# A change to a kernel

A Trainium2 kernel in raw Bass. Each change is traced through the code before it is run; then its result is given, and at the end why.

## The inputs

From the reference program:

~~~python
kernel_name = 'mk_conv_attn_hybrid_d2_conv_nhwc256_r2_672dbb'
~~~

The reference program's inputs, by name, type and shape:

~~~text
x: float32 [4, 32, 32, 128]
L0_conv_v_w: float32 [128, 256]
L0_conv_v_b: float32 [256]
L0_conv_qd_w: float32 [128, 144]
L0_conv_qd_b: float32 [144]
L0_conv_qs_w: float32 [128, 72]
L0_conv_qw_w: float32 [128, 72]
L0_conv_qw_b: float32 [72]
L0_conv_out_w: float32 [256, 128]
L0_conv_out_b: float32 [128]
L0_conv_prior: float32 [1, 1, 1, 1, 9, 2]
L0_conv_dscale: float32 [1, 1, 1, 8, 1, 1]
L1_attn_W_x: float32 [256, 128]
L1_attn_b_x: float32 [256]
L1_attn_W_slice: float32 [32, 32]
L1_attn_b_slice: float32 [32]
L1_attn_W_temp: float32 [1, 32]
L1_attn_b_temp: float32 [1]
L1_attn_W_out: float32 [128, 256]
L1_attn_b_out: float32 [128]
L1_ffn_Wr: float32 [128, 8]
L1_ffn_br: float32 [8]
L1_ffn_ln_g: float32 [8, 128]
L1_ffn_ln_b: float32 [8, 128]
L1_ffn_W1: float32 [8, 128, 512]
L1_ffn_b1: float32 [8, 512]
L1_ffn_W2: float32 [8, 512, 128]
L1_ffn_b2: float32 [8, 128]
~~~

## The kernel

This version passes the check below. Parts that the changes do not touch are left out, as marked.

~~~python
from contextlib import ExitStack
from collections import namedtuple
import concourse.bass as bass
from concourse import mybir
F32 = mybir.dt.float32
I32 = mybir.dt.int32
U32 = mybir.dt.uint32
ALU = mybir.AluOpType
ACT = mybir.ActivationFunctionType
AX = mybir.AxisListType.X
P = 128
B, HH, WW, C = 4, 32, 32, 128
N = HH * WW
NT = N // P
TILES = B * NT
G, GC, K = 8, 32, 9
# ... lines 17 to 23 left out
SET_TILES = NI * NA
# ... lines 25 to 34 left out
QN = SET_TILES * G * K
COLUMN_STEPS = NT + (SET_TILES - NT) // 2
TURN_STEPS = G // 2
MAX_SCALE = 6.0
GN_GROUP = 4
HG, S, DH = 4, 32, 32
LOG_NEG_LOG_EPS = 2.625792
EPS = 1e-5
E, HID = 8, 512
HJ = HID // P
EJ = E * HJ
TOP = 2
ROWS = TOP * NT + E - 1
TURNS = (ROWS + 3) // 4
CHUNKS = (0, 8, 16, ROWS)
RING = 4
GROUP_SLOTS = PARTS * len(CHUNK_SETS)
SLOTS = G * GROUP_SLOTS
LAST = IMAGES_GROUPS * GROUP_SLOTS
ALL_CHUNKS = LAST // PARTS
PREP_SLOTS = 22
# ... lines 56 to 65 stand in the diff
TURN_SLOT, JOIN_SLOT = 10, 12
PE_STEPS = {9: ("turn_tn",), 11: ("temps",), 16: ("logits0",), 17: ("logits1",), 18: ("logits2",), 19: ("logits3",),
# ... lines 68 to 91 stand in the diff
LATE_WIDE = 8
LATE_LOADS = {1: (4,), 2: (5,), 3: (6,), 4: (7, 8, 9, 10, 11), 7: (12, 13), **{i: (i + 6,) for i in range(8, ROWS - 6)}}
# ... lines 94 to 99 stand in the diff
conv_consts weights_turned ffn_turned turned_copied ln_cols_copied setup_done weights_joined joined_copied
biases_joined own_wait
x_transposed x_copied out_bias_added gn_chain channel_stats group_mean spread group_var group_std normalised
differenced columns_summed columns_biased values_copied sigmoid_done position_chain edges_taken edge_chain
weights_ready
rows_turned rows_copied values_stored rows_stored
rows_even rows_odd values_even values_odd
x_away x_within x_ready y_away y_within y_ready a_summed a_taken a_lifted out_summed out_copied
projected half_projected half_added conv_added
ln_chain ln_stats ln_std ln_recip tile_normalised tn_turned tnT_copied
temps_summed scale_chain rtemp_ready bout_added logits_summed logits_biased logits_done
max_chain max_done exp_done norm_chain scale_done e_turned e_copied diagonal_made slice_sums sums_copied
eid_summed bdE_done M_summed M_copied
attn_out attn_added en_chain en_stats1 en_std1 en_stats2 en_std2 en_ready
# ... lines 114 to 120 stand in the diff
"""
def lifted(n):
    slot = n % SLOTS
    return slot % 2 == 1 and (n < SLOTS or 8 < slot < 56)
LIFTED = [0]
for _n in range(LAST):
    LIFTED.append(LIFTED[-1] + lifted(_n))
def prep_steps(table, slot):
    return [(b, step) for b in range(1, B) for when, step in table if PREP_SLOTS * (b - 1) + when == slot]
def turn_of(b, slot):
    slots = TURN_ROWS_SLOTS if b < B - 1 else LAST_TURN_SLOTS
    return [q for q in range(TURNS) if slots[q] == slot]
def tile_slots(b):
    return LATE_TILE_SLOTS if b == LATE else TILE_SLOTS
LATE_HIDDEN_BANKS = (6, 6, 3, 6, 6, 6, 6, 6) + (5, 6) * 8
LATE_EXPERT_BANKS = (7, 2, 1, 7, 7, 7, 7, 7) + (0, 7) * 8
def tiles_before(banks, i):
    return max([j + 1 for j in range(i) if banks[j] == banks[i]], default=0)
def gelu_of(b, slot):
    slots = LATE_GELU_SLOTS if b == LATE else TILE_SLOTS
# ... lines 141 to 143 left out
def pick_slot(b):
    return LATE_PICK_SLOT if b == LATE else PICK_SLOT
def add_slot(b):
    return LATE_ADD_SLOT if b == LATE else ADD_SLOT
def works(b, slot):
    return [(image, at) for image, at in ((b - 2, slot + SLOTS), (b - 1, slot)) if image >= 0]
def tail_works(slot):
    return [(B - 1, slot + TAIL_FIRST), (LATE, slot + SLOTS)]
def last_of(table, slot):
    return [step for when, step in table if when < slot][-1:]
def share_of(slot, first, slots, count):
    at = slot - first
    return range(count * at // slots, count * (at + 1) // slots) if 0 <= at < slots else range(0)
def conv_attn_moe(nc, t_in, out):
    x_d = t_in["x"].rearrange("b h w c -> (b h w) c").rearrange("(b t p) c -> b p t c", t=NT, p=P)
    out_d = out.rearrange("b h w c -> (b h w) c").rearrange("(b t p) c -> b p t c", t=NT, p=P)
    with ExitStack() as ctx:
# ... lines 161 to 172 left out
        token_dram = nc.dram_tensor("token_rows", [TOP * N + ROWS * P, C], F32, kind="Internal").ap()
        values_dram = nc.dram_tensor("group_values", [B, G, N, GC], F32, kind="Internal").ap()
# ... lines 175 to 179 left out
        wv = sb("wv", [C, G * GC])
        qbias = sb("qbias", [P, COLS])
        vbias = sb("vbias", [P, G * GC])
        prior_b = sb("prior_b", [P, K, 2])
        dscale_b = sb("dscale_b", [P, G])
        outw = sb("outw", [P, G, C])
# ... lines 186 to 204 left out
        picked = sb("picked", [P, TOP * NT, C])
# ... lines 206 to 216 left out
        earlier = sb("earlier", [P, P])
# ... lines 218 to 221 left out
        vd = sb("vd", [P, 2, GRID, GC])
# ... lines 223 to 228 left out
        at = [0]
# ... lines 230 to 236 left out
        v_flat = part(NT * G * GC)
# ... lines 238 to 261 left out
        at[0] = 0
        tn_tok = part(NT * C).rearrange("p (t c) -> p t c", t=NT)
        tnT = part(N)
# ... lines 265 to 275 left out
        at[0] = 0
# ... lines 277 to 280 left out
        row_marks = part(TOP * NT * E).rearrange("p (c t e) -> p c t e", c=TOP, e=E)
# ... lines 282 to 285 left out
        at[0] = REGION - ROWS * C - ROWS * P - 2 * HID
# ... lines 287 to 292 left out
        last_xn = y_flat[:, 2 * N:2 * N + TOP * NT * (C + 1)].rearrange("p (m c) -> p m c", c=C + 1)
        numbers = y_flat[:, 2 * N + TOP * NT * (C + 1):2 * N + TOP * NT * (C + 1) + 4 * (TOP * NT + ROWS)]            .rearrange("p (w n) -> p w n", w=4)
# ... lines 295 to 298 left out
        tail_ring = tuple(buffer.rearrange("p (w n) -> p w n", w=2) for buffer in (
# ... lines 300 to 308 left out
        def turned_rows(b, i):
            return xsT[:, i, :] if b < B - 1 else last_xsT[:, i, :]
# ... lines 311 to 332 left out
        chosen = sb("chosen", [P, TOP, NT, E])
# ... lines 334 to 338 left out
        row_f32 = sb("row_f32", [P, TOP * NT])
        row_no = sb("row_no", [P, 2, TOP * NT], U32)
# ... lines 341 to 343 left out
        scale_col = sb("scale_col", [P, 2, ROWS])
        shift_col = sb("shift_col", [P, 2, ROWS])
        b1_col = sb("b1_col", [P, 2, ROWS, HJ])
        g_w = sb("g_w", [P, 2, TOP, NT])
# ... lines 348 to 354 left out
        ps = ctx.enter_context(nc.psum_tensor("ps", [P, 8, 512], F32))
# ... lines 356 to 369 left out
        def hidden_bank(b, i):
            return LATE_HIDDEN_BANKS[i] if b == LATE else 6 if b < LATE else i % 4
        def expert_bank(b, i):
            return LATE_EXPERT_BANKS[i] if b == LATE else 7 if b < LATE else 4 + i % 2
# ... lines 374 to 377 left out
        def ring_part(b, i, w):
            if b == B - 1:
                return tail_ring[i % RING][:, w, :]
            if b == LATE and i >= LATE_WIDE:
# ... lines 382 to 384 left out
        def ring_done(b, i):
            if b == LATE and i >= LATE_WIDE:
# ... lines 387 to 390 left out
                return ring_loaded[r], LATE * len(range(r, ROWS, RING)) + LATE_WIDE // RING + use + 1
            return ring_loaded[i % RING], b * len(range(i % RING, ROWS, RING)) + i // RING + 1
        tiles_loaded = (s.tiles_loaded_0, s.tiles_loaded_1, s.tiles_loaded_2)
# ... lines 394 to 419 left out
        def own_wait(eng):
            eng.sem_inc(s.own_wait, 1)
        block = ctx.enter_context(nc.Block())
        loads = {"conv": 0, "rest": 0}
        @block.sync
        def _(sp):
            def load(dst, src, which="rest"):
                loads[which] += 1
                sp.dma_start(dst, src).then_inc(s.weights_loaded if which == "rest" else s.conv_weights_loaded, 16)
            def bc(ap, n, rows=P):
                return ap.rearrange("(o n) -> o n", o=1).broadcast_to([rows, n])
            def load_conv_weights():
                nk = G * K
                load(wd_raw, t_in["L0_conv_qd_w"], "conv")
                load(wq[:, 2 * nk:3 * nk], t_in["L0_conv_qs_w"], "conv")
                load(wq[:, 3 * nk:4 * nk], t_in["L0_conv_qw_w"], "conv")
                load(wv[:, :], t_in["L0_conv_v_w"], "conv")
                load(bd_raw, bc(t_in["L0_conv_qd_b"], 2 * nk), "conv")
                load(prior_b[:, :, :].rearrange("p k d -> p (k d)"),
                     bc(t_in["L0_conv_prior"].rearrange("a b c d k x -> (a b c d k x)"), 2 * K), "conv")
# ... lines 440 to 451 stand in the diff
                    load(ws_raw[h * S:(h + 1) * S, :].rearrange("p (j d) -> p j d", j=HG),
                         t_in["L1_attn_W_slice"].rearrange("g (o d) -> g o d", o=1).broadcast_to([S, HG, DH]))
                load(lng, t_in["L1_ffn_ln_g"])
                load(lnb, t_in["L1_ffn_ln_b"])
                load(b1_raw, t_in["L1_ffn_b1"].rearrange("e (j p) -> (e j) p", p=P))
                load(boutb_b[:, :], bc(t_in["L1_attn_b_out"], C))
                load(bx_b[:, :], bc(t_in["L1_attn_b_x"], 256))
                with nc.allow_non_contiguous_dma(reason="bias columns of a few hundred numbers"):
                    load(bx_col[:, :], t_in["L1_attn_b_x"].rearrange("(h p) -> p h", p=P))
                    for h in range(HG):
                        load(bslice_raw[h * S:(h + 1) * S, :], t_in["L1_attn_b_slice"].rearrange("(p o) -> p o", o=1))
                        load(wt_col[h * S:(h + 1) * S, :], t_in["L1_attn_W_temp"].rearrange("o p -> p o"))
                load(btemp_col[:, :], bc(t_in["L1_attn_b_temp"], 1))
                load(wr[:, :], t_in["L1_ffn_Wr"])
                load(br_b[:, :], bc(t_in["L1_ffn_br"], E))
                for j in range(NT // 4):
                    load(b2[32 * j:32 * j + E, :], t_in["L1_ffn_b2"])
                sp.wait_ge(s.sort_consts, 5)
                sp.dma_start(sorted_dram.rearrange("(i p) c -> p i c", p=P),
                             zeros[:, 0:C].rearrange("p (o c) -> p o c", o=1).broadcast_to([P, ROWS, C]))\
# ... lines 472 to 475 left out
            def store_values(b):
                sp.wait_ge(s.columns_biased, COLUMN_STEPS * b + 1)
                sp.wait_ge(s.values_copied, (NT - 1) * (b + 1))
                for g in range(G):
                    sp.dma_start(values_dram[b][g].rearrange("(t p) c -> p t c", p=P),
                                 v_sb[:, :, g * GC:(g + 1) * GC]).then_inc(s.values_stored, 16)
# ... lines 482 to 504 left out
            def store_image(b):
                sp.wait_ge(s.rows_added, TOP * NT * (b + 1))
                sp.dma_start(out_d[b], image(b)).then_inc(s.image_stored, 16)
            def load_choices():
                sp.wait_ge(s.rows_scattered, 16 * ROWS)
                sp.wait_ge(s.rows_added, TOP * NT * (B - 1))
                both = picked[:, :, :].rearrange("p (k t) c -> p k t c", k=TOP)
                rows = token_dram[0:TOP * N, :].rearrange("(k t p) c -> p k t c", k=TOP, p=P)
                for h in range(2):
                    half = slice(h * NT // 2, (h + 1) * NT // 2)
                    for c in range(TOP):
                        sp.dma_start(both[:, c, half, :], rows[:, c, half, :]).then_inc(choices_loaded[h], 16)
                for h in range(2):
                    half = slice(h * NT // 2, (h + 1) * NT // 2)
                    sp.wait_ge(s.rows_added, TOP * NT * (B - 1) + TOP * NT // 2 * (h + 1))
                    sp.dma_start(out_d[B - 1][:, half, :], image(B - 1)[:, half, :]).then_inc(s.image_stored, 16)
            def load_weights(b, i):
# ... lines 522 to 524 left out
                if b == LATE and i >= LATE_WIDE:
# ... lines 526 to 534 left out
                sp.dma_start(ring_part(b, i, 0), t_in["L1_ffn_W1"][bass.ds(e, 1), :, :].rearrange("e d h -> d (e h)"))\
                  .then_inc(loaded, 16)
                sp.dma_start(ring_part(b, i, 1).rearrange("p (j d) -> p j d", j=HJ),
                             t_in["L1_ffn_W2"][bass.ds(e, 1), :, :].rearrange("e (j p) d -> p (e j) d", p=P))\
                  .then_inc(loaded, 16)
            def load_experts():
                sp.wait_ge(s.out_summed, IMAGES_GROUPS)
                for e in range(E):
                    sp.dma_start(resident[:, e, 0, :], t_in["L1_ffn_W1"][e]).then_inc(s.experts_resident, 16)
                    sp.dma_start(resident[:, e, 1, :].rearrange("p (j d) -> p j d", j=HJ),
                                 t_in["L1_ffn_W2"][e].rearrange("(j p) d -> p j d", p=P))\
                      .then_inc(s.experts_resident, 16)
            def load_rows(b):
                sp.wait_ge(s.rows_sorted, 16 * TOP * NT * (b + 1))
# ... lines 549 to 555 left out
            def store_rows_out(b, q):
                sp.wait_ge(s.expert_copied, ROWS * b + CHUNKS[q + 1])
                if b:
                    sp.wait_ge(s.rows_picked, 16 * TOP * NT * b)
                sp.dma_start(expert_dram.rearrange("(i p) c -> p i c", p=P)[:, CHUNKS[q]:CHUNKS[q + 1], :],
                             row_chunk(b, q)).then_inc(s.expert_stored, 16)
            def weights_after(b, i):
                if b == LATE:
                    return LATE_LOADS.get(i, ())
                return (i - 1 + RING,) if i and i - 1 + RING < ROWS else ()
            def work(b, slot):
# ... lines 567 to 578 left out
                if b < B - 1 and slot == (LATE_LAST_SLOT if b == LATE else LAST_SLOT):
                    store_image(b)
            def side(b, slot):
                if b == 0:
                    for image_no, step in prep_steps(SP_PREP, slot):
                        if step == 11:
                            store_values(image_no)
                        else:
                            store_rows(image_no)
                for b_, at in (works(b, slot) if b < B else tail_works(slot)):
                    work(b_, at)
# ... lines 590 to 611 left out
        def _(pl):
# ... lines 613 to 678 left out
            def number_tokens():
                pl.wait_ge(s.a_summed, LAST)
                pl.iota(counted, pattern=[[P, TOP * NT + ROWS]], base=1, channel_multiplier=1).then_inc(s.number_chain, 1)
# ... lines 682 to 684 left out
                pl.tensor_copy(last_xn[:, :, C], unowned[:, 0:TOP * NT]).then_inc(s.tokens_numbered, 1)
            def scatter_rows(i):
                if i in CHUNKS[0:3]:
                    pl.wait_ge(s.places_found, CHUNKS.index(i) + 1)
                pl.wait_ge(s.expert_copied, ROWS * (B - 1) + i + 1)
                pl.indirect_dma_start(token_dram,
                                      bass.IndirectOffsetOnAxis(ap=place_no[:, i:i + 1], axis=0),
                                      last_rows[:, i, 0:C], None).then_inc(s.rows_scattered, 16)
            def pick_rows(b, m):
                if m == 0:
                    pl.wait_ge(s.expert_stored, 16 * 3 * (b + 1))
                    if b:
                        pl.wait_ge(s.rows_added, TOP * NT * b)
                pl.indirect_dma_start(picked[:, m, :], None, expert_dram,
                                      bass.IndirectOffsetOnAxis(ap=row_no[:, b % 2, m:m + 1], axis=0))\
                  .then_inc(s.rows_picked, 16)
            def side(b, slot):
                for b_, at in (works(b, slot) if b < B else tail_works(slot)):
                    for m in share_of(at, SORT_SLOT, SORT_SLOTS, TOP * NT):
                        sort_rows(b_, m)
                    if b_ == B - 1:
                        for i in tile_of(b_, at):
# ... lines 707 to 713 stand in the diff
                if first == 0:
                    wait_rows(pl, ig)
                if ch >= DEPTH:
                    pl.wait_ge(s.a_summed, PARTS * (ch - DEPTH + 1))
                pl.tensor_tensor(ysb[:, ch % DEPTH, 0:sets, NU - 1, :],
                                 rows_of(ig)[:, 1, first:first + sets].rearrange("p (s o) -> p s o", o=1)
                                 .broadcast_to([P, sets, GRID]),
                                 count[:, :].rearrange("p (o q) -> p o q", o=1).broadcast_to([P, sets, GRID]),
                                 ALU.subtract).then_inc(s.y_away, 1)
            def weigh(ch):
                ig, first, sets = chunk_of(ch)
                pl.wait_ge(s.y_within, ch + 1)
                for u in range(NU):
                    pl.tensor_tensor(ysb[:, ch % DEPTH, 0:sets, u, :], ysb[:, ch % DEPTH, 0:sets, NU - 1, :],
                                     rows_of(ig)[:, 2 + u, first:first + sets].rearrange("p (s o) -> p s o", o=1)
                                     .broadcast_to([P, sets, GRID]), ALU.mult).then_inc(s.y_ready, 1)
            pl.wait_ge(s.small_constants, 2)
            y_distances(0)
            y_distances(1)
            weigh(0)
# ... lines 734 to 747 left out
        def _(pe):
            later_steps = [later for slot in range(SLOTS) for later in prep_steps(PE_PREP, slot)]
            def prepare(b, step):
# ... lines 751 to 769 left out
                elif step < TURN:
                    c = step - COLUMN
# ... lines 772 to 783 left out
                    if c < NT:
# ... lines 785 to 787 left out
                        pe.matmul(ps[:, bank + 1, 0:G * GC], xdiff[:, c * P:(c + 1) * P], wv[:, :],
# ... lines 789 to 847 left out
                                             skip_group_check=True)
                last.then_inc(s.a_summed, 1)
            def contract(ig):
                pe.wait_ge(values_loaded[ig % 2], 16 * 4 * (ig // 2 + 1))
                wait_taken(pe, GROUP_SLOTS * (ig + 1))
                xs = GRID // 4
                for k in range(xs):
                    for d in range(4):
                        for j in range(4):
                            rows, jc = slice(32 * j, 32 * j + 32), (j + d) % 4
                            x = jc * xs + k
                            last = pe.matmul(ps[32 * jc:32 * jc + 32, j, 0:NI * AM], vd[rows, ig % 2, x, :],
                                             asb[rows, x, :, :].rearrange("p i n -> p (i n)"),
                                             start=(k == 0), stop=(k == xs - 1), skip_group_check=True)
                last.then_inc(s.out_summed, 1)
            def project(ig):
                pe.wait_ge(s.out_copied, 4 * (ig + 1))
                for t in range(NT):
                    last = pe.matmul(pcol(project_bank(ig), t), osp[:, ig % 2, t // 4, t // 2 % 2, t % 2 * P:(t % 2 + 1) * P],
                                     outw[:, ig % G, :], start=True, stop=True)
                    if ig == IMAGES_GROUPS - 1 and t == NT // 2 - 1:
                        last.then_inc(s.half_projected, 1)
                last.then_inc(s.projected, 1)
            def wait_for_prepared(b, step):
                if step == 0:
                    pe.wait_ge(s.x_copied, b + 1)
                elif step == 2:
                    pe.wait_ge(s.spread, b + 1)
                elif step == 3:
                    pe.wait_ge(s.group_std, b + 1)
                elif step < TURN:
                    c = step - COLUMN
                    pe.wait_ge(s.columns_biased, COLUMN_STEPS * b + c + 1)
                    if c:
                        pe.wait_ge(s.values_copied, (NT - 1) * b + min(c, NT - 1))
                else:
                    pe.wait_ge(s.rows_copied, TURN_STEPS * b + step - TURN + 1)
            def wait_for_step(b, step):
                if step == "turn_tn":
                    pe.wait_ge(s.tnT_copied, b + 1)
                elif step == "temps":
                    pe.wait_ge(s.scale_chain, 2 * b + 1)
                elif step[:-1] == "logits":
                    pe.wait_ge(s.logits_done, 4 * b + int(step[-1]) + 1)
                elif step in ("turn_e0", "turn_e1"):
                    pe.wait_ge(s.e_copied, 2 * b + int(step[-1]) + 1)
# ... lines 894 to 906 left out
                    pe.wait_ge(s.slots_ready, b + 1)
                elif step == "turn_gate":
                    pe.wait_ge(s.gateT_copied, b + 1)
                else:
                    pe.wait_ge(s.b2_added, b + 1)
            def wait_for_banks(b, slot):
                if b == 0:
                    for image_no in range(1, B):
                        for step in last_of(PE_PREP, slot - PREP_SLOTS * (image_no - 1)):
                            wait_for_prepared(image_no, step)
                    if slot > TURN_SLOT:
                        pe.wait_ge(s.turned_copied, 2)
                        pe.wait_ge(s.ln_cols_copied, 4)
                    if slot > JOIN_SLOT:
                        pe.wait_ge(s.joined_copied, 2)
                        pe.wait_ge(s.biases_joined, 1)
                    return
                if b == 1:
                    pe.wait_ge(s.rows_copied, TURN_STEPS * B)
                for image_no, at in works(b, slot):
                    for step in last_of([(when, step) for when in PE_STEPS for step in PE_STEPS[when]], at):
# ... lines 928 to 933 stand in the diff
            def attend(b, step):
                woven = b < B - 1
                if step == "turn_tn":
                    pe.wait_ge(s.tile_normalised, b + 1)
                    pe.wait_ge(s.joined_copied, 2)
                    pe.wait_ge(s.biases_joined, 1)
                    if b and woven:
                        pe.wait_ge(s.hidden_ready, ROWS * b)
                        pe.wait_ge(s.expert_copied, ROWS * b)
                    for t in range(NT):
                        last = pe.transpose(pcol(bank_of(b, 0), t), tn_tok[:, t, :], ident[:, :])
                    last.then_inc(s.tn_turned, 1)
                elif step == "temps":
                    pe.wait_ge(s.tnT_copied, b + 1)
                    for i in range(4):
                        h, c = i // 2, i % 2
                        last = pe.matmul(ps[32 * i:32 * i + 32, bank_of(b, 3), :], wtc[:, h * DH:(h + 1) * DH],
                                         tnT[:, c * 512:(c + 1) * 512], start=True, stop=True)
                    last.then_inc(s.temps_summed, 1)
                elif step[:-1] == "logits":
# ... lines 954 to 961 left out
                    else:
                        pe.wait_ge(s.hidden_ready, ROWS * LATE + 3)
                        pe.wait_ge(s.expert_copied, ROWS * LATE + 1 + i)
                    bank = bank_of(b, 6 + i)
                    pe.matmul(ps[:, bank, :], wc[:, h * P:(h + 1) * P], tnT[:, c * 512:(c + 1) * 512],
# ... lines 967 to 1026 left out
                              start=False, stop=True, skip_group_check=True).then_inc(s.ranks_summed, 1)
                elif step == "turn_gate":
                    if woven:
                        pe.wait_ge(s.slots_ready, b + 1)
                    bank = bank_of(b, 18)
                    for t in range(NT):
                        rows, h = gate_strip(t)
                        last = pe.matmul(ps[rows, bank, h * P:(h + 1) * P], gate[:, t, :], ident[:, :], start=True, stop=True)
                    last.then_inc(s.gate_turned, 1)
                elif step == "b2":
                    pe.wait_ge(s.gateT_copied, b + 1)
                    pe.wait_ge(s.slots_ready, b + 1)
                    for t in (0, 4, 1, 5, 2, 6, 3, 7):
                        rows, h = gate_strip(t)
                        last = pe.matmul(pcol(bank_of(b, 19), t), gateT[rows, h, :], b2[rows, :], start=True, stop=True)
                    last.then_inc(s.b2_summed, 1)
            def turn_rows(b, q):
                pe.wait_ge(tiles_loaded[q // 2], 16 * (b + 1))
                pe.wait_ge(s.b2_added, b + 1)
                if q == 0 and b == B - 1:
                    pe.wait_ge(s.hidden_ready, ROWS * b)
# ... lines 1048 to 1053 stand in the diff
            def hidden(b, i):
                if b < B - 1:
# ... lines 1056 to 1067 stand in the diff
                    last = pe.matmul(ps[:, hidden_bank(b, i), j * P:(j + 1) * P], ring_part(b, i, 0)[:, j * P:(j + 1) * P],
                                     turned_rows(b, i), start=True, stop=True)
                last.then_inc(s.hidden_summed, 1)
            def finish(b, i):
                pe.wait_ge(s.hidden_ready, ROWS * b + i + 1)
                if b < B - 1:
                    free = tiles_before(LATE_EXPERT_BANKS, i) if b == LATE else i
                    if free:
                        pe.wait_ge(s.expert_copied, ROWS * b + free)
                elif i >= 2:
                    pe.wait_ge(s.expert_copied, ROWS * b + i - 1)
                for j in range(HJ):
                    last = pe.matmul(ps[:, expert_bank(b, i), 0:C], hT[:, i % 2, j, :],
                                     ring_part(b, i, 1)[:, j * P:(j + 1) * P], start=(j == 0), stop=(j == HJ - 1))
                last.then_inc(s.expert_summed, 1)
            def tile(b, i):
                if i < ROWS:
                    hidden(b, i)
                if i:
                    finish(b, i - 1)
            def work(b, slot):
                for step in PE_STEPS.get(slot, ()):
                    attend(b, step)
                for q in turn_of(b, slot):
# ... lines 1092 to 1094 left out
            def side(b, slot):
                if b == 0:
                    for image_no, step in prep_steps(PE_PREP, slot):
                        prepare(image_no, step)
# ... lines 1099 to 1102 left out
                for b_, at in (works(b, slot) if b < B else tail_works(slot)):
                    work(b_, at)
            pe.wait_ge(s.constants_made, 5)
            for _, step in PE_PREP:
# ... lines 1107 to 1146 left out
        def _(act):
            act.wait_ge(s.small_constants, 1)
            def prepare(b, step):
# ... lines 1150 to 1152 left out
                elif step == 3:
                    act.wait_ge(s.group_var, b + 1)
                    act.activation(gn_std[:, :], ps[:, 7, 0:1], ACT.Sqrt, bias=eps_col[:, :]).then_inc(s.group_std, 1)
                elif step < COLUMN + NT:
                    c = step - COLUMN
                    if c == 1 and b:
                        act.wait_ge(s.values_stored, 16 * G * b)
                    act.wait_ge(s.columns_summed, COLUMN_STEPS * b + c + 1)
                    act.activation(v_sb[:, c, :], ps[:, prep_bank(b, c) + 1, 0:G * GC], ACT.Copy)\
                       .then_inc(s.values_copied, 1)
                elif step == 27:
                    act.wait_ge(s.position_chain, 3 * b + 3)
                    places = q_flat[:, 0:2 * QN]
                    act.activation(places, places, ACT.Relu, bias=width_col[0:SETS, :], scale=-1.0)\
                       .then_inc(s.edges_taken, 1)
                elif step == SCALE:
                    act.wait_ge(s.columns_biased, COLUMN_STEPS * (b + 1))
                    scale = q_flat[:, 2 * QN:3 * QN]
                    act.activation(scale, scale, ACT.Sigmoid).then_inc(s.sigmoid_done, 1)
# ... lines 1172 to 1195 left out
            def x_edges(ch):
                act.wait_ge(s.x_away, ch + 1)
                away = xsb[:, ch % DEPTH, 0:chunk_of(ch)[2], NV - 1, :]
                act.activation(away, away, ACT.Relu, bias=1.0, scale=-1.0).then_inc(s.x_within, 1)
            def x_ramp(ch, v):
                act.wait_ge(s.x_within, ch + 1)
                sets = chunk_of(ch)[2]
                act.activation(xsb[:, ch % DEPTH, 0:sets, v, :], xsb[:, ch % DEPTH, 0:sets, NV - 1, :], ACT.Relu,
                               bias=pick[:, v:v + 1], scale=-1.0).then_inc(s.x_ready, 1)
# ... lines 1205 to 1221 left out
            def attend(b, step):
                if step == "std":
                    act.wait_ge(s.ln_stats, b + 1)
                    act.activation(f_sd[:, :], f_mv[:, :, 1], ACT.Sqrt, bias=eps_col[:, :]).then_inc(s.ln_std, 1)
                elif step == "tnT":
                    act.wait_ge(s.tn_turned, b + 1)
                    act.activation(tnT, two(bank_of(b, 0)), ACT.Copy).then_inc(s.tnT_copied, 1)
                elif step[:-1] == "logits":
# ... lines 1230 to 1234 left out
                    act.activation(own(b).eT[:, h, c * 512:(c + 1) * 512], ps[:, bank_of(b, 6 + i), :], ACT.Identity,
                                   bias=bslice_col[:, h:h + 1]).then_inc(s.logits_biased, 1)
                elif step == "warm":
                    act.activation(a_warm[:, :], eps_col[:, :], ACT.Exp)
                elif step in ("exp0", "exp1"):
                    soften(b, int(step[-1]))
                elif step in ("e0", "e1"):
# ... lines 1242 to 1250 left out
                elif step == "M":
                    act.wait_ge(s.M_summed, b + 1)
                    act.wait_ge(s.scale_done, b + 1)
                    for h in range(2):
                        act.activation(own(b).Msb[:, h, :], ps[:, bank_of(b, 13), h * P:(h + 1) * P], ACT.Copy,
                                       scale=a_sc[:, h:h + 1]).then_inc(s.M_copied, 1)
                elif step == "std1":
                    act.wait_ge(s.en_stats1, b + 1)
                    act.activation(f_sd[:, :], norms[:, :, 1], ACT.Sqrt, bias=eps_col[:, :]).then_inc(s.en_std1, 1)
                elif step == "std2":
                    act.wait_ge(s.en_stats2, b + 1)
                    act.activation(f_sd[:, :], norms[:, :, 3], ACT.Sqrt, bias=eps_col[:, :]).then_inc(s.en_std2, 1)
# ... lines 1263 to 1268 left out
                elif step == "xn":
                    if b == B - 1:
                        act.wait_ge(s.xn_ready, b + 1)
                        act.activation(last_xn[:, NT:2 * NT, 0:C], last_xn[:, 0:NT, 0:C], ACT.Copy)\
                           .then_inc(s.xn_copied, 1)
                elif step == "gateT":
                    bank = bank_of(b, 18)
                    act.wait_ge(s.gate_turned, b + 1)
                    act.wait_ge(s.xn_ready, b + 1)
                    act.activation(gateT, ps[:, bank, 0:4 * P].rearrange("p (h n) -> p h n", n=P), ACT.Copy)\
                       .then_inc(s.gateT_copied, 1)
            def soften(b, h):
                act.wait_ge(s.max_done, 2 * b + h + 1)
                act.activation(own(b).eT[:, h, :], own(b).eT[:, h, :], ACT.Exp, bias=a_nmax[:, h:h + 1],
                               accum_out=a_sum[:, h:h + 1]).then_inc(s.exp_done, 1)
            def gelu(b, i):
                act.wait_ge(s.hidden_summed, ROWS * b + i + 1)
                act.wait_ge(s.columns_ready, b + 1)
                if i >= 2:
                    act.wait_ge(s.expert_summed, ROWS * b + i - 1)
                for j in range(HJ):
# ... lines 1290 to 1298 stand in the diff
                if b == 0:
                    for image_no, step in prep_steps(ACT_PREP, slot):
                        prepare(image_no, step)
                    if slot == TURN_SLOT:
                        turn_weights()
                    if slot == JOIN_SLOT:
                        join_weights()
                for b_, at in (works(b, slot) if b < B else tail_works(slot)):
                    work(b_, at)
            for _, step in ACT_PREP:
                if step < TURN + 2 or step == SCALE:
                    prepare(0, step)
            act.wait_ge(s.small_constants, 7)
            for ch in range(2):
                x_edges(ch)
                for v in range(NV):
                    x_ramp(ch, v)
                prepare(0, TURN + 2 + ch)
            for n in range(LAST):
                ch, part_no = n // PARTS, n % PARTS
                side(n // SLOTS, n % SLOTS)
# ... lines 1320 to 1334 left out
        def _(dve):
# ... lines 1336 to 1370 left out
            def conv_constants():
                nk = G * K
                dve.wait_ge(s.conv_weights_loaded, 16 * loads["conv"])
# ... lines 1374 to 1384 left out
            def prepare(b, step):
# ... lines 1386 to 1420 left out
                elif step < COLUMN + COLUMN_STEPS:
                    c = step - COLUMN
# ... lines 1423 to 1427 left out
                    dve.wait_ge(s.columns_summed, COLUMN_STEPS * b + c + 1)
# ... lines 1429 to 1433 left out
                    if c == 0:
                        columns = dve.tensor_tensor(v_sb[:, c, :], ps[:, bank + 1, 0:G * GC], vbias[:, :], ALU.add)
# ... lines 1436 to 1541 left out
            def attend(b, step):
                img = image(b)
                one = lambda t: x_tok[:, b * NT + t, :]
                if step == "stats":
# ... lines 1546 to 1561 left out
                elif step == "normalise":
# ... lines 1563 to 1570 left out
                elif step == "bout":
# ... lines 1572 to 1574 left out
                elif step == "temps":
# ... lines 1576 to 1579 left out
                elif step == "recip0":
                    dve.reciprocal(own(b).rtemp[:, 0:256], own(b).temp[:, 0:256])
                elif step == "recip1":
# ... lines 1583 to 1645 left out
                elif step == "normalise2":
# ... lines 1647 to 1681 left out
            def find_gates(b):
                dve.wait_ge(s.exp_ready, b + 1)
                chain(s.gate_chain, dve.tensor_scalar(g_den[:, :], g_e[:, :], 1.0, None, ALU.add), 8 * b + 1)
                if b >= 2:
                    dve.wait_ge(s.rows_added, TOP * NT * (b - 1))
                chain(s.gate_chain, dve.reciprocal(g_w[:, b % 2, 0, :], g_den[:, :]), 8 * b + 2)
                chain(s.gate_chain, dve.tensor_tensor(g_w[:, b % 2, 1, :], g_w[:, b % 2, 0, :], g_e[:, :], ALU.mult), 8 * b + 3)
                for c in range(TOP):
# ... lines 1690 to 1703 left out
            def find_rows(b):
# ... lines 1705 to 1716 left out
                chain(s.rank_chain, dve.tensor_tensor(
                    row_marks, chosen[:, :, :, :],
                    row_base.rearrange("p (o t) e -> p o t e", o=1).broadcast_to([P, TOP, NT, E]),
# ... lines 1720 to 1722 left out
                if b >= 2:
                    dve.wait_ge(s.rows_picked, 16 * TOP * NT * (b - 1))
# ... lines 1725 to 1729 left out
            def find_columns(b, step):
                CC = 5
                if step == 0:
                    chain(s.own_chain, dve.tensor_tensor(owner, reached[:, :, 0:E], reached[:, :, 1:E + 1],
                                                         ALU.subtract), CC * b + 1)
                    one = owner_col[:, :, 0, :]
                    chain(s.own_chain, dve.tensor_tensor(one, owner, across(lngT[:, :], ROWS), ALU.mult),
                          CC * b + 2)
                    dve.tensor_reduce(scale_col[:, b % 2, :], one, AX, ALU.add)
                    two_ = owner_col[:, :, 1, :]
                    chain(s.own_chain, dve.tensor_tensor(two_, owner, across(lnbT[:, :], ROWS), ALU.mult),
                          CC * b + 3)
                    chain(s.own_chain, dve.tensor_reduce(shift_col[:, b % 2, :], two_, AX, ALU.add), CC * b + 4)
                elif step == 1:
                    for j in range(HJ):
                        last = dve.tensor_tensor(owner_col[:, :, j, :], owner,
                                                 across(b1_turned[:, :].rearrange("p (e j) -> p e j", j=HJ)[:, :, j],
                                                        ROWS), ALU.mult)
                    chain(s.own_chain, last, CC * b + 5)
                else:
                    dve.tensor_reduce(b1_col[:, b % 2, :, :].rearrange("p i j -> p (i j)"), owner_col
                                      .rearrange("p i j e -> p (i j) e"), AX, ALU.add).then_inc(s.columns_ready, 1)
            def scale_rows(b, q):
# ... lines 1753 to 1759 stand in the diff
            def find_homes(q):
                tiles = slice(CHUNKS[q], CHUNKS[q + 1])
                number = last_rows[:, tiles, C]
                dve.wait_ge(tiles_loaded[q], 16 * B)
                dve.wait_ge(s.tokens_numbered, 1)
                chain(s.place_chain, dve.scalar_tensor_tensor(
                    place_f[:, tiles], number, 0.0, unowned[:, TOP * NT:TOP * NT + ROWS][:, tiles],
                    ALU.is_equal, ALU.mult), q + 1)
                dve.scalar_tensor_tensor(place_no[:, tiles], number, -1.0, place_f[:, tiles], ALU.add, ALU.add)\
                   .then_inc(s.places_found, 1)
            def copy_rows(b, i):
                dve.wait_ge(s.expert_summed, ROWS * b + i + 1)
                dve.tensor_copy(rows_of_tile(b, i), ps[:, expert_bank(b, i), 0:C]).then_inc(s.expert_copied, 1)
            def copy_weights(i):
                if i == 0:
                    dve.wait_ge(s.experts_resident, 16 * 2 * E)
                    dve.wait_ge(s.tiles_ready, B)
                if i < RING:
                    dve.wait_ge(s.expert_summed, ROWS * LATE + LATE_WIDE + 2 * RING + i + 1)
                else:
                    dve.wait_ge(s.expert_summed, ROWS * (B - 1) + i - RING + 1)
                e = dve.value_load(owner_no[0:1, (B - 1) % 2, i:i + 1], min_val=0, max_val=E - 1)
                dve.tensor_copy(tail_ring[i % RING], resident[:, bass.ds(e, 1), :, :].rearrange("p e w n -> p (e w) n"))\
                   .then_inc(s.tail_weights_copied, 1)
            def add_rows(b, m):
                if b < B - 1:
                    c, t = m // NT, m % NT
                    first = TOP * NT * b + t + 1
                else:
                    half, c, t = m // NT, m // (NT // 2) % TOP, m // NT * (NT // 2) + m % (NT // 2)
                    first = TOP * NT * b + TOP * NT // 2 * half + t % (NT // 2) + 1
                if b == B - 1:
                    if m % NT == 0:
                        dve.wait_ge(choices_loaded[half], 16 * TOP)
                elif m == 0:
                    dve.wait_ge(s.rows_picked, 16 * TOP * NT * (b + 1))
# ... lines 1796 to 1802 left out
            def work(b, slot):
                for step in (DVE_STEPS if b < B - 1 else DVE_LAST).get(slot, ()):
                    attend(b, step)
                for q in turn_of(b, slot):
                    scale_rows(b, q)
                for i in tile_of(b, slot):
                    if b == B - 1 and i in CHUNKS[0:3]:
                        find_homes(CHUNKS.index(i))
                    if i:
                        copy_rows(b, i - 1)
                        if b == LATE and 0 <= i - LATE_WIDE - 2 * RING - 2 < RING:
# ... lines 1814 to 1816 left out
                for m in share_of(slot, add_slot(b), ADD_SLOTS, TOP * NT):
                    add_rows(b, m)
            def side(b, slot):
                if b == 0:
                    for image_no, step in prep_steps(DVE_PREP, slot):
                        prepare(image_no, step)
# ... lines 1823 to 1826 left out
                for b_, at in (works(b, slot) if b < B else tail_works(slot)):
                    work(b_, at)
            small_constants()
            for _, step in DVE_PREP:
# ... lines 1831 to 1874 left out
~~~

## The check

Each version is built for the chip and then run in the instruction-level simulator with its race detector on. The run must end, and the outputs must be finite and agree with the reference within bounds. A version can fail by a data race, a semaphore race, a deadlock, NaN or inf, wrong values, a read of memory that it has not written, or a refusal by the build. The simulator fills memory that was never written with NaN and refuses most reads of bytes that still belong to an earlier tile.

## Change 1, to the kernel above

~~~diff
--- before.py
+++ after.py
@@ -56,10 +56,10 @@
 COLUMN_SLOTS = tuple(range(13, 13 + COLUMN_STEPS))
 COLUMN, TURN, SCALE = 4, 30, 40
 TURN_PREP = tuple((31 + h, TURN + h) for h in range(TURN_STEPS))
-PE_PREP = ((0, 0), (5, 2), (8, 3)) + tuple((COLUMN_SLOTS[c], COLUMN + c) for c in range(COLUMN_STEPS)) + TURN_PREP
-ACT_PREP = (((0, 0), (8, 3)) + tuple((COLUMN_SLOTS[c], COLUMN + c) for c in range(1, NT))
+PE_PREP = ((2, 0), (6, 2), (8, 3)) + tuple((COLUMN_SLOTS[c], COLUMN + c) for c in range(COLUMN_STEPS)) + TURN_PREP
+ACT_PREP = (((2, 0), (8, 3)) + tuple((COLUMN_SLOTS[c], COLUMN + c) for c in range(1, NT))
             + ((23, SCALE), (27, 27)) + TURN_PREP)
-DVE_PREP = (((1, 1), (5, 2), (9, 3), (10, 20), (11, 15))
+DVE_PREP = (((3, 1), (6, 2), (9, 3), (10, 20), (11, 15))
             + tuple((COLUMN_SLOTS[c], COLUMN + c) for c in range(COLUMN_STEPS))
             + ((24, SCALE), (25, 21), (26, 22), (27, 16), (28, 19), (29, 23)))
 SP_PREP = ((23, 11), (35, 12))
@@ -68,24 +68,24 @@
             21: ("turn_e0",), 23: ("turn_e1",), 25: ("sums",), 26: ("eid",), 27: ("M",), 28: ("out",),
             35: ("turn_xt",), 36: ("router",),
             43: ("ranks",), 44: ("turn_gate",), 45: ("b2",)}
-ACT_STEPS = {5: ("std",), 9: ("tnT",), 16: ("logits0",), 17: ("logits1",), 18: ("logits2",), 19: ("logits3", "exp0"),
+ACT_STEPS = {7: ("std",), 9: ("tnT",), 16: ("logits0",), 17: ("logits1",), 18: ("logits2",), 19: ("logits3", "exp0"),
              21: ("e0", "exp1"), 23: ("e1",), 25: ("sums",), 27: ("M",),
              31: ("std1",), 35: ("xt",), 36: ("std2",), 38: ("exp",), 42: ("xn",), 44: ("gateT",)}
-DVE_STEPS = {3: ("stats",), 6: ("normalise",), 8: ("bout",), 11: ("temps",), 12: ("recip0",), 14: ("recip1",),
+DVE_STEPS = {3: ("stats",), 7: ("normalise",), 8: ("bout",), 11: ("temps",), 12: ("recip0",), 14: ("recip1",),
              16: ("logits0",), 17: ("logits1", "max0"), 18: ("logits2",), 19: ("logits3", "max1"),
              23: ("diagonal",), 25: ("norms",), 26: ("bdE",), 28: ("add",), 29: ("stats1",),
              32: ("normalise1",), 34: ("stats2",), 36: ("top",), 38: ("normalise2",), 40: ("gates",), 43: ("rows",),
              44: ("columns0",), 45: ("b2",), 46: ("columns1",), 47: ("columns2",)}
-ACT_LAST = {**ACT_STEPS, 15: ("warm",), 20: ("exp1",), 19: ("logits3", "exp0"), 21: ("e0",)}
-DVE_LAST = {**DVE_STEPS, 12: ("recip0", "recip1"), 14: (), 38: (), 41: ("normalise2",)}
+ACT_LAST = {**ACT_STEPS, 5: ("std",), 7: (), 15: ("warm",), 20: ("exp1",), 19: ("logits3", "exp0"), 21: ("e0",)}
+DVE_LAST = {**DVE_STEPS, 6: ("normalise",), 7: (), 12: ("recip0", "recip1"), 14: (), 38: (), 41: ("normalise2",)}
 WEIGHT_SLOT = 45
 SORT_SLOT, SORT_SLOTS = 44, 12
 ROW_SLOT = 56
 TURN_ROWS_SLOTS = (61, 61, 62, 62, 63, 63)
 LAST_TURN_SLOTS = (61, 62, 65, 69, 73, 77)
 TILE_SLOTS = tuple(range(64, 88))
-PICK_SLOT, PICK_SLOTS = 89, 12
-ADD_SLOT, ADD_SLOTS = 101, 5
+PICK_SLOT, PICK_SLOTS = 89, 24
+ADD_SLOT, ADD_SLOTS = 113, 5
 LAST_SLOT = ADD_SLOT + ADD_SLOTS
 TAIL_FIRST = 3
 LATE = B - 2
@@ -94,6 +94,7 @@
 LATE_TILE_SLOTS = tuple(SLOTS + at for at in (2, 9, 10, 11, 16, 26, 29, 33) + tuple(range(40, 40 + ROWS + 1 - 8)))
 LATE_GELU_SLOTS = tuple(SLOTS + at for at in (2, 9, 10, 11, 23, 26, 29, 35) + tuple(range(40, 40 + ROWS + 1 - 8)))
 LATE_PICK_SLOT, LATE_ADD_SLOT, LATE_LAST_SLOT = SLOTS + 58, SLOTS + 74, SLOTS + 84
+LATE_PICK_SLOTS = 12
 assert len(TILE_SLOTS) == ROWS + 1 and len(TURN_ROWS_SLOTS) == TURNS
 EVENTS = """
 constants_made small_constants conv_weights_loaded weights_loaded x_first_loaded x_rest_loaded
@@ -114,7 +115,7 @@
 xn_ready xt_turned xt_copied router_summed router_chain exp_ready gate_chain gate_done gate_turned
 gateT_copied b2_summed b2_added
 sort_consts rows_zeroed own_chain ranks_summed rank_chain slots_ready tiles_ready columns_ready rows_sorted
-tiles_loaded_0 tiles_loaded_1 tiles_loaded_2 tiles_turned tiles_scaled
+tiles_loaded_0 tiles_loaded_1 tiles_loaded_2 tiles_turned tiles_scaled even_scaled
 ring_0 ring_1 ring_2 ring_3 wide_0 wide_1 wide_2 wide_3 experts_resident tail_weights_copied
 hidden_summed hidden_ready expert_summed expert_copied expert_stored rows_picked rows_added image_stored
 number_chain tokens_numbered place_chain places_found last_zeroed xn_copied rows_scattered choices_loaded_0 choices_loaded_1
@@ -440,12 +441,11 @@
                 load(dscale_b[:, :], bc(t_in["L0_conv_dscale"].rearrange("a b c g k x -> (a b c g k x)"), G), "conv")
                 load(qbias[:, 3 * nk:4 * nk], bc(t_in["L0_conv_qw_b"], nk), "conv")
                 load(outb_b[:, :], bc(t_in["L0_conv_out_b"], C), "conv")
-                for j in range(4):
-                    load(outw[j * GC:(j + 1) * GC, :, :],
-                         t_in["L0_conv_out_w"].rearrange("(g c) o -> c g o", g=G), "conv")
                 sp.wait_ge(s.constants_made, EARLY_CLEAR)
                 load(vbias[0:1, :], bc(t_in["L0_conv_v_b"], G * GC, 1), "conv")
             def load_other_weights():
+                for j in range(4):
+                    load(outw[j * GC:(j + 1) * GC, :, :], t_in["L0_conv_out_w"].rearrange("(g c) o -> c g o", g=G))
                 load(wx_raw, t_in["L1_attn_W_x"].rearrange("(h p) c -> p h c", p=P))
                 load(wout_raw, t_in["L1_attn_W_out"])
                 for h in range(HG):
@@ -707,7 +707,7 @@
                             if i:
                                 scatter_rows(i - 1)
                     else:
-                        for m in share_of(at, pick_slot(b_), PICK_SLOTS, TOP * NT):
+                        for m in share_of(at, pick_slot(b_), PICK_SLOTS if b_ < LATE else LATE_PICK_SLOTS, TOP * NT):
                             pick_rows(b_, m)
             def y_distances(ch):
                 ig, first, sets = chunk_of(ch)
@@ -928,6 +928,7 @@
                         wait_for_step(image_no, step)
                     for q in last_of([(TURN_ROWS_SLOTS[q], q) for q in range(TURNS)], at):
                         pe.wait_ge(s.tiles_scaled, TURNS * image_no + q + 1)
+                        pe.wait_ge(s.even_scaled, TURNS * image_no + q + 1)
                     for i in last_of([(tile_slots(image_no)[i], i) for i in range(ROWS + 1)], at):
                         pe.wait_ge(s.hidden_ready, ROWS * image_no + min(i + 1, ROWS))
                         pe.wait_ge(s.expert_copied, ROWS * image_no + i)
@@ -1048,6 +1049,7 @@
                     pe.wait_ge(s.expert_copied, ROWS * b)
                 elif q >= 2:
                     pe.wait_ge(s.tiles_scaled, TURNS * b + q - 1)
+                    pe.wait_ge(s.even_scaled, TURNS * b + q - 1)
                 for i in range(4 * q, min(4 * q + 4, ROWS)):
                     last = pe.transpose(ps[:, 6 + q % 2, i % 4 * P:(i % 4 + 1) * P], rows_of_tile(b, i), ident[:, :])
                 last.then_inc(s.tiles_turned, 1)
@@ -1056,12 +1058,14 @@
                     loaded, fills = ring_done(b, i)
                     pe.wait_ge(loaded, 32 * fills)
                     pe.wait_ge(s.tiles_scaled, TURNS * (b + 1))
+                    pe.wait_ge(s.even_scaled, TURNS * (b + 1))
                     free = tiles_before(LATE_HIDDEN_BANKS, i) if b == LATE else i
                     if free:
                         pe.wait_ge(s.hidden_ready, ROWS * b + free)
                 else:
                     pe.wait_ge(s.tail_weights_copied, i + 1)
                     pe.wait_ge(s.tiles_scaled, TURNS * b + i // 4 + 1)
+                    pe.wait_ge(s.even_scaled, TURNS * b + i // 4 + 1)
                     if i >= 4:
                         pe.wait_ge(s.hidden_ready, ROWS * b + i - 3)
                 for j in range(HJ):
@@ -1290,9 +1294,19 @@
                     last = act.activation(hT[:, i % 2, j, :], ps[:, hidden_bank(b, i), j * P:(j + 1) * P], ACT.Gelu,
                                           bias=b1_col[:, b % 2, i, j:j + 1])
                 last.then_inc(s.hidden_ready, 1)
+            def scale_rows(b, q):
+                if q == 0:
+                    act.wait_ge(s.columns_ready, b + 1)
+                act.wait_ge(s.tiles_turned, TURNS * b + q + 1)
+                for i in range(4 * q, min(4 * q + 4, ROWS), 2):
+                    last = act.activation(turned_rows(b, i), ps[:, 6 + q % 2, i % 4 * P:(i % 4 + 1) * P], ACT.Identity,
+                                          bias=shift_col[:, b % 2, i:i + 1], scale=scale_col[:, b % 2, i:i + 1])
+                last.then_inc(s.even_scaled, 1)
             def work(b, slot):
                 for step in (ACT_STEPS if b < B - 1 else ACT_LAST).get(slot, ()):
                     attend(b, step)
+                for q in turn_of(b, slot):
+                    scale_rows(b, q)
                 for i in gelu_of(b, slot):
                     gelu(b, i)
             def side(b, slot):
@@ -1753,7 +1767,7 @@
                 if q == 0:
                     dve.wait_ge(s.columns_ready, b + 1)
                 dve.wait_ge(s.tiles_turned, TURNS * b + q + 1)
-                for i in range(4 * q, min(4 * q + 4, ROWS)):
+                for i in range(4 * q + 1, min(4 * q + 4, ROWS), 2):
                     last = dve.tensor_scalar(turned_rows(b, i), ps[:, 6 + q % 2, i % 4 * P:(i % 4 + 1) * P],
                                              scale_col[:, b % 2, i:i + 1], shift_col[:, b % 2, i:i + 1], ALU.mult, ALU.add)
                 last.then_inc(s.tiles_scaled, 1)
~~~

### Trace

1. Hunks in order.
- Prep tables: PE and ACT step 0 move from slot 0 to 2, PE and DVE step 2 from 5 to 6, DVE step 1 from 1 to 3.
- Step tables: ACT "std" moves 5 to 7 and DVE "normalise" 6 to 7 for b < 3. `ACT_LAST` and `DVE_LAST` keep 5 and 6.
- `PICK_SLOTS` 12 to 24, `ADD_SLOT` 101 to 113, so `LAST_SLOT` goes 106 to 118.
- New `LATE_PICK_SLOTS = 12` and new semaphore `even_scaled`.
- The four `outw` loads move from the "conv" group (`conv_weights_loaded`) to the "rest" group (`weights_loaded`).
- Pool `side`: pick share is 24 slots for b < LATE, 12 for LATE.
- PE: four waits on `even_scaled`, each beside a wait on `tiles_scaled` with the same value.
- ACT: new `scale_rows` reads `ps[:, 6 + q % 2, ...]` for even i and writes `turned_rows(b, i)`, called from `work`.
- DVE `scale_rows` keeps only odd i, same bank.

2. Constants. NT = 8, ROWS = 16 + 8 - 1 = 23, TURNS = 26 // 4 = 6, LATE = 2. `TILE_SLOTS` has 24 = ROWS + 1 entries, which agrees with the assert. The definitions of `PARTS` and `CHUNK_SETS` are left out. `lifted` tests `8 < slot < 56`, `TURN_ROWS_SLOTS` reach 63, and `LATE_TILE_SLOTS` start at SLOTS + 2, which fits SLOTS = 80. This value is used below as an inference.

3. Prep tables. Does a moved step wait on something issued later? The order inside each table is unchanged: PE 0, 2, 3 at slots 2, 6, 8; ACT 0, 3 at 2, 8; DVE 1, 2, 3 at 3, 6, 9. Producer and consumer pairs that shared a slot still share one (step 0 on PE and ACT, step 2 on PE and DVE). `wait_for_banks` takes `last_of(PE_PREP, ...)` from the same table, so its waits follow the move. The bodies of steps 0 to 2 are left out. No cycle shows in the printed lines.

4. "std" and "normalise". ACT at slot 7 waits `ln_stats >= b + 1`, raised by DVE "stats" at slot 3. DVE "normalise" at slot 7 follows it (body left out), and PE "turn_tn" at slot 9 waits `tile_normalised >= b + 1`. The chain runs 3, 7, 7, 9. For b = 3 the override `7: ()` removes the duplicates, so each step runs once per image and the counts hold.

5. Pick and add slots. `share_of(at, 89, 24, 16)`: at = 89 gives range(0, 0), 90 gives m = 0, 91 gives m = 1, 112 gives range(15, 16). All 16 rows are picked once. Adds run at 113 to 117 and the store at 118, below 2 * 80 = 160, so `works` still reaches them as `slot + SLOTS`. Image b + 1 picks at its own slot 90 and waits `rows_added >= 16 * (b + 1)`, raised about 53 slots earlier. `find_rows(b)` at slot 43 waits for the picks of b - 2, long finished. For LATE the picks cover SLOTS + 58 to + 69, as before, ahead of the adds at SLOTS + 74. Image b's add at 113 is slot 33 of image b + 1, and `g_w` and `row_no` are indexed by `b % 2`, so the neighbours use the other half. Closed by those waits.

6. `outw`. The reader is `project`: `outw[:, ig % G, :]`, whose only printed wait is `out_copied`. Is the load ordered before `project(0)`? It now counts on `weights_loaded`. PE waits `turned_copied >= 2` once `slot > TURN_SLOT` in image 0, which would carry the order if the weight turn waits for the full `16 * loads["rest"]` and `project(0)` comes after slot 10. Those lines are left out, so this stays open as a possible race. `16 * loads["conv"]` is counted at build time and drops by 64 together with the loads.

7. Counts of `even_scaled`. q = 0: ACT takes i = 0, 2 and DVE 1, 3. q = 2: ACT 8, 10 and DVE 9, 11. q = 5: `min(24, 23)` = 23, so ACT takes 20, 22 and DVE takes 21. Both loops are non-empty, `last` is defined, and each semaphore rises once per q, six per image. PE's waits `TURNS * b + q - 1`, `TURNS * (b + 1)` and `TURNS * b + i // 4 + 1` are therefore reachable, and the increment sits on an engine instruction.

8. Cycle check for the new ACT work. At slot 61 PE turns q = 0, 1; ACT and DVE scale them in slot 61. At slot 62 PE waits `even_scaled >= 6b + 1` for q = 2, raised in slot 61. `columns_ready` comes from slot 47. For b = 3, tile i needs q = i // 4: q = 2 at slot 65 for tile 8 at slot 72, q = 5 at slot 77 for tile 20 at slot 84. In ACT's `work` the scaling precedes `gelu` in the same slot, and PE's turns precede its tiles. No circular wait appears.

9. Operands of the new activation. The input is fp32 PSUM, which ScalarE may read. `bias` and `scale` are `[P, 1]` SBUF columns; the Trainium skill, "ScalarE: Activation LUTs", says both may be per-partition pointer operands and that the engine computes func(scale * in + bias), which equals DVE's mult then add. `scale_col` and `shift_col` are written in `find_columns` step 0, before the reduce that raises `columns_ready`, and ACT waits on that at q = 0. The SBUF writes go to different i on the two engines, so they are disjoint, and PE's `hidden` waits on both semaphores.

10. The PSUM reads. Are ACT and DVE kept apart on bank `6 + q % 2`? For b = 0, q = 0, PE writes four transposes into bank 6 and raises `tiles_turned` to 1.
- ACT: `act.wait_ge(s.tiles_turned, TURNS * b + q + 1)`, then reads bank 6 columns 0:128 and 256:384.
- DVE: `dve.wait_ge(s.tiles_turned, TURNS * b + q + 1)`, then reads bank 6 columns 128:256 and 384:512.

Both read all 128 partitions, hence all four quadrants. Both are released by the same increment. ACT never waits on `tiles_scaled`, DVE never waits on `even_scaled`; only PE waits on either. q = 1 follows in the same slot with no wait between the two engines, in bank 7, and q = 5 repeats the pattern (ACT columns 0:128 and 256:384, DVE 128:256). The Trainium skill, "PSUM — Partial Sum Buffer", states that two engines on the same bank and quadrant at once collide, a ScalarE read against a VectorE read included and also at disjoint columns, and that guarding must be by bank and quadrant, not by address. The kernel is raw Bass, and none of the written semaphores joins these two reads. This is an unordered PSUM bank conflict, present in the dependency structure on every schedule, first at image 0's slot 61.

11. Weighing. The counts close (steps 5, 7), no cycle shows (steps 3, 4, 8), and the new operands are legal (step 9). The `outw` order in step 6 is possible as a race but depends on left-out lines; were it real, it would come earlier and be of the same kind. The conflict of step 10 is shown in full by the printed lines and does not depend on timing for being unordered. The forecast is that the build succeeds and the race detector stops the run on ACT's and DVE's unordered reads of PSUM bank 6 in `scale_rows`.

Verdict before the run: it fails with a data race (chance of passing: 10 in 100).

### Result

The version failed with a data race.

~~~text
PsumBankConflict: PSUM bank conflict (core 0): Activation READ(ps) and the earlier DVE READ(ps) both use PSUM bank 6, partitions 0-31, and nothing orders them: the earlier instruction is DVE instruction #568 and engine Activation is only synchronized with DVE instructions through #563.
Prior Instruction I-20354 : DVE TensorScalarPtr out=[dt.float32@region_set+5152:[[11680, 128], [1, 128]]] in=[dt.float32@ps_set+3456:[[4096, 128], [1, 128]], dt.float32@scale_col_set+3:[[46, 128], [1, 1]], dt.float32@shift_col_set+3:[[46, 128], [1, 1]]] op0=AluOpType.mult reverse0=False op1=AluOpType.add reverse1=False apply_transpose=False is_tensor_scalar_addr=False is_scalar_tensor_tensor=False is_tensor_tensor_scan=False negate_second_output=False  update:S[tiles_scaled]++1
Current Instruction I-17489 : ACT Activation wait:S[tiles_turned]>=1 out=[dt.float32@region_set+4768:[[11680, 128], [1, 128]]] in=[dt.float32@ps_set+3072:[[4096, 128], [1, 128]], dt.float32@shift_col_set:[[46, 128], [1, 1]], dt.float32@scale_col_set:[[46, 128], [1, 1]], 0] func=ActivationFunctionType.Identity 
~~~

## Trying a fix

Step 10 already found this fault. The message names image 0, q = 0: DVE I-20354 is row i = 3 (scale_col+3) and raises tiles_scaled; ACT I-17489 is i = 0, waiting only on tiles_turned >= 1. Both read PSUM bank 6. DVE needs an even_scaled wait for the same q.

~~~diff
--- before.py
+++ after.py
@@ -1768,4 +1768,5 @@
                     dve.wait_ge(s.columns_ready, b + 1)
                 dve.wait_ge(s.tiles_turned, TURNS * b + q + 1)
+                dve.wait_ge(s.even_scaled, TURNS * b + q + 1)
                 for i in range(4 * q + 1, min(4 * q + 4, ROWS), 2):
                     last = dve.tensor_scalar(turned_rows(b, i), ps[:, 6 + q % 2, i % 4 * P:(i % 4 + 1) * P],
~~~

DVE reads bank 6 + q % 2 only after ACT's last read for that q; PE's waits on both semaphores order q + 2. ACT never waits on tiles_scaled, and both engines take q at the same slot, so no cycle shows. The run reached image 0's scaling without complaint about outw, which makes that race unlikely. What remains is a hidden fault in the moved picks or tail, or a left-out wait of the DVE loop. Chance of passing: 83 in 100.

The patched version passed the check.

The pass confirms that one wait cures the conflict: within a q, DVE's reads now follow ACT's, though the patched version was not run on a chip. ACT keeps its even rows. The overlap of the two engines inside one q is given up; the waits leave ACT's q + 1 and DVE's q free to overlap in different banks. ACT could instead wait on `tiles_scaled`; that was not tried.

## Why change 1 failed

The deciding rule is in the Trainium skill, "PSUM — Partial Sum Buffer": two engines on one bank and quadrant at once collide, read against read included, whatever the columns. Before the change DVE alone read these transposes, so these reads came from one engine, and the rule is between two.

A chip would be harmed when the reads overlap: that page reports `PSUM_COLLISION` and mostly wrong data for colliding readers (not run on a chip).

The trace in hindsight. The forecast was right, and step 10 decided it.

Step 2 inferred SLOTS = 80 from printed slot numbers, because the definitions of `PARTS` and `CHUNK_SETS` are left out; step 5 uses it. Steps 3 and 4 rested on left-out bodies, and step 6 on left-out waits.

The patched version keeps the moved `outw` loads, the new prep and step tables and the pick and add slots, and it passed. That settles the doubt of step 6 and bears out the checks of steps 3 to 5 and 7 to 9, for the simulator's check only.

To carry over. When a raw Bass change divides PSUM evacuation between ScalarE and VectorE, compute bank and quadrant for each engine's reads. Disjoint columns released by one shared semaphore still conflict unless the engines use different banks or quadrants, or waits order the reads of one after those of the other, directly or through a third engine, as PE's waits do here between q and q + 2.
